# A change to a kernel

A Trainium2 kernel in raw Bass. Each change is traced through the code before it is run; then its result is given, and at the end why.

## The inputs

From the reference program:

~~~python
kernel_name = 'mk_seq_postln_d1_jaxref_r8_f2b1ae'
~~~

The reference program's inputs, by name, type and shape:

~~~text
L0_attn_hidden_states: float32 [2, 512, 512]
L0_attn_w_in: float32 [1284, 512]
L0_attn_conv_w: float32 [768, 4]
L0_attn_conv_b: float32 [768]
L0_attn_A_log: float32 [4]
L0_attn_D: float32 [4]
L0_attn_dt_bias: float32 [4]
L0_attn_w_out: float32 [512, 512]
L0_attn_ln1_w: float32 [512]
L0_attn_ln2_w: float32 [512]
L0_attn_gate_w: float32 [1792, 512]
L0_attn_up_w: float32 [1792, 512]
L0_attn_down_w: float32 [512, 1792]
L0_ffn_w_gate: float32 [1376, 512]
L0_ffn_w_up: float32 [1376, 512]
L0_ffn_w_down: float32 [512, 1376]
~~~

## The kernel

This version passes the check below. Parts that the changes do not touch are left out, as marked.

~~~python
from contextlib import ExitStack
import numpy as np
import concourse.bass as bass
from concourse import mybir
F32 = mybir.dt.float32
F32R = mybir.dt.float32r
BF16 = mybir.dt.bfloat16
FP8 = mybir.dt.float8e4
ALU = mybir.AluOpType
ACT = mybir.ActivationFunctionType
P = 128
NB, L, D = 2, 512, 512
KD = D // P
NC = L // P
NT = NB * NC
H = 4
NX = 2 + H
NZ = H
TAPS = 4
FM = 1792 // P
I = 1376
FF = -(-I // P)
NIN = (NX + NZ) // 2
EPS = 1e-5
RAW = 2 * KD * P
SCAN_ACT = 6
FILL = 8
NPRE = 11
def build_schedule():
    steps, loads = [], []
    def load(kind, *which):
        loads.append((kind, *which))
        return ("load", len(loads) - 1)
    def scan_parts(b):
        parts = []
# ... lines 36 to 50 left out
    parts = scan_parts(0)
# ... lines 52 to 62 stand in the diff
        if 2 <= j < NX + 2:
# ... lines 64 to 66 left out
        if j == NX + NZ - 2:
            steps.append(("dt", 1))
# ... lines 69 to 74 stand in the diff
        before, after, last = parts.pop(0)
        if j >= NX + NZ - 2:
            early, middle, _ = later.pop(0)
            before, after = before + early, after + middle
        convolve = j < NX and j % 2 == 1
        steps += before + ([("conv", 1, j - 1)] if convolve else []) + [("inproj", 1, j)] + after
        steps += ([("conv", 1, j)] if convolve else []) + last
        if j in (2, 4, 6):
# ... lines 83 to 114 stand in the diff
            steps += [("m1", f - 1), ("p4", f - 1)]
        if f + 1 < FM:
            steps.append(("gsplit", f + 1))
# ... lines 118 to 157 stand in the diff
        steps += between[:2]
# ... lines 159 to 197 stand in the diff
    for s in SCHEDULE:
        kind, at = s[0], s[1:]
# ... lines 200 to 205 left out
        elif kind in ("p6", "p3"):
# ... lines 207 to 213 left out
        elif kind in ("turn1", "ln1t", "scales", "dtturn"):
# ... lines 215 to 219 left out
        elif kind in ("outproj", "turn2", "ffndown"):
# ... lines 221 to 229 left out
def layer_kernel(nc, hidden, w_in, w_dt, conv_w, conv_b, a_log, d_skip, dt_bias, w_out, ln1_w, ln2_w,
                 w_gu, w_dn, f_gu, f_dn, out):
    with ExitStack() as ctx:
        def sb(name, shape, dt=F32, scope=ctx):
            return scope.enter_context(nc.sbuf_tensor(name, shape, dt))
        def sem(name):
            return ctx.enter_context(nc.semaphore(name))
        x = sb("x", [P, NT, D])
        xT_h = sb("xT_h", [P, KD, NB * L], F32R)
        xT_l = sb("xT_l", [P, KD, NB * L], F32R)
        raw = sb("raw", [P, RAW_SLOTS, RAW])
        ident = sb("ident", [P, P])
# ... lines 242 to 263 left out
        scl = sb("scl", [P, 16])
        sb("to_line", [P, FILL])
        turning = ExitStack()
        nrm = sb("nrm", [P, 2, D], F32, turning)
        turning.close()
        qtmp = sb("qtmp", [P, 2 * RAW], BF16)
        def overlay(*tiles):
            scope, end, made = ExitStack(), 0, []
            for name, offset, shape, dt in tiles:
                if offset > end:
                    sb(f"up_to_{name}", [P, (offset - end) // 4], F32, scope)
                made.append(sb(name, shape, dt, scope))
                end = offset + int(np.prod(shape[1:])) * {F32: 4, F32R: 4, BF16: 2, FP8: 1}[dt]
# ... lines 277 to 283 stand in the diff
            ("wout_h", 81920, [P, 2, RAW], F32R), ("wout_l", 90112, [P, 2, RAW], F32R),
            ("decay", 98304, [P, H * P], F32), ("ecs", 100352, [P, H * P], F32), ("xnbn", 102400, [P, 2 * P], F32),
            ("xs", 103424, [P, H * P], F32), ("state", 105472, [P, 2, H * P], F32), ("yt", 109568, [P, H * P], F32),
            ("yt_h", 111616, [P, H * P], F32R), ("yt_l", 113664, [P, H * P], F32R),
# ... lines 288 to 294 stand in the diff
            ("tT_h", 0, [P, 3, 2, L], F32R), ("tT_l", 12288, [P, 3, 2, L], F32R),
            ("alpha", 24576, [P, GA_SLOTS, 2, L], F32R), ("act", 36864, [P, FM, 2, L], F32),
# ... lines 297 to 304 stand in the diff
            ("q_dn", 110592, [P, FF, D], F32R))
        xbc, sz = (xbc0, xbc1), (sz0, sz1)
        psA = ctx.enter_context(nc.psum_tensor("psA", [P, 4, 512], F32))
        psB = ctx.enter_context(nc.psum_tensor("psB", [P, 4, 512], F32))
# ... lines 309 to 312 left out
        raw_loaded = [sem(f"raw_loaded{i}") for i in range(RAW_SLOTS)]
        high_ready = sem("high_ready")
        low_ready = sem("low_ready")
# ... lines 316 to 347 left out
        u_ready = sem("u_ready")
        acth_ready = sem("acth_ready")
        actl_ready = sem("actl_ready")
# ... lines 351 to 354 left out
        gb_high = sem("gb_high")
# ... lines 356 to 362 stand in the diff
        p_done = sem("p_done")
# ... lines 364 to 366 left out
        s12_ready = sem("s12_ready")
# ... lines 368 to 373 stand in the diff
        ln1_ready = sem("ln1_ready")
# ... lines 375 to 382 left out
        def bank_b(job):
            return psB[:, JOB_B[job] % 4, :]
        def freed_a(job):
            return a_free[JOB_A[job] % 4], JOB_A[job] // 4 + 1
        def freed_b(job):
            return b_free[JOB_B[job] % 4], JOB_B[job] // 4 + 1
        def done_a(job):
            return a_done, DONE_A.index(job) + 1
        def done_b(job):
            return b_done, DONE_B.index(job) + 1
        def done_p(kind, f):
            return p_done, PRODUCTS.index((kind, f)) + 1
        def bank_of(job):
            return bank_a(job) if job in JOB_A else bank_b(job)
        def freed(job):
# ... lines 398 to 403 stand in the diff
            return slice(c * P, (c + 1) * P)
        def load_number(*load):
            return LOADS.index(load)
        def split_count(*load):
# ... lines 408 to 439 stand in the diff
        NORMS = [s for s in SCHEDULE if s[0] in ("norm1", "outproj", "ln1", "ln2")]
# ... lines 441 to 460 left out
        def down_width(p):
            return RAW if 2 * p + 1 < FF else D
        block = ctx.enter_context(nc.Block())
        @block.sync
# ... lines 465 to 471 stand in the diff
            for t in range(2, NC):
# ... lines 473 to 479 left out
            for n, (kind, *at) in enumerate(LOADS):
# ... lines 481 to 487 stand in the diff
                    for t in range(NC, NT):
                        load_x(t)
                if n == 2:
                    sp.dma_start(ln2_sb[:], ln2_w.to_broadcast([P, D])).then_inc(ln2_loaded, 16)
# ... lines 492 to 496 left out
        def _(pool):
            chain = [0]
            def link(ins):
                chain[0] += 1
                ins.then_inc(pool_chain, 1)
                pool.wait_ge(pool_chain, chain[0])
# ... lines 503 to 529 left out
            def low_part_of_input(n):
                high, low = split_parts(n)
# ... lines 532 to 552 left out
            def up_to_query(t):
                b, c = t // NC, t % NC
                pool.wait_ge(dt_ready, b + 1)
                if t >= 1:
                    last = ((t - 1) // NC, (t - 1) % NC)
# ... lines 558 to 565 left out
                nc.gpsimd.tensor_tensor(heads(dt_until[:]), tri[:].unsqueeze(1).to_broadcast([P, H, P]),
                                        dtT[:, b, H * c:H * c + H].unsqueeze(2).to_broadcast([P, H, P]), ALU.mult)\
# ... lines 568 to 582 stand in the diff
                    low_parts_of_sums(at[0])
# ... lines 584 to 592 left out
                elif kind == "decay":
                    b, c = at
                    t = NC * b + c
                    if c < NC - 1:
# ... lines 597 to 599 left out
                        if i >= 1:
                            before = (b, c - 1) if c else (b - 1, NC - 2)
# ... lines 602 to 605 left out
                    if c > 0:
                        i = (NC - 1) * b + c - 1
                        pool.wait_ge(*freed_b(("csb", b, c)))
                        pool.wait_ge(xbc_ready, NX * (b + 1))
                        nc.gpsimd.tensor_tensor(heads(ecs[:]), heads(ecs[:]), xbc[b][:, 2:NX, chunk(c)], ALU.mult)\
                            .then_inc(cs_scaled, 1)
                    pool.wait_ge(*freed_b(("cb", b, c)))
                    pool.wait_ge(diag_ready, 1)
                    nc.gpsimd.tensor_tensor(decay[:], decay[:], diag_d[:], ALU.add).then_inc(att_ready, 1)
# ... lines 615 to 624 stand in the diff
                    pool.wait_ge(bn_ready, i + 1)
                    reciprocal_deviation(step, mv[:, i, 1:2], 1.0)
                elif kind == "inter":
# ... lines 628 to 630 left out
                    pool.wait_ge(*freed_a(("fu", b, f)))
                    nc.gpsimd.tensor_tensor(int_l[:, f, :], prod_t[:, n % 2, :], int_h[:, f, :].bitcast(F32),
                                            ALU.subtract).then_inc(int_ready, 1)
        @block.scalar
        def _(s):
            def prepare():
                s.wait_ge(consts_loaded, N_CONST)
                s.wait_ge(wdt_ready, 1)
                nc.scalar.activation(wdt[:, :, 0:H], wdt_raw[:], ACT.Copy).then_inc(wdt_ready, 1)
                nc.scalar.activation(aneg[:], alog_sb[:], ACT.Exp).then_inc(aexp_ready, 1)
# ... lines 641 to 654 stand in the diff
                    raw_arrived(s, n)
                    if what == "sumgu":
                        parts = [(slice(0, RAW // 2), f), (slice(RAW // 2, RAW), FF + f)]
                    else:
                        wide = down_width(f)
                        parts = [(slice(k, k + D), None) for k in range(0, wide, D)]
# ... lines 661 to 686 left out
                elif kind == "gsplit":
                    f = at[0]
                    if f >= 2:
                        s.wait_ge(*done_p("p3", f - 2))
# ... lines 691 to 694 left out
                elif kind == "norm1":
                    t = at[0]
                    s.wait_ge(x_loaded[t], 16)
                    nc.scalar.activation(xn[:, t, :], x[:, t, :], ACT.Square, accum_out=sq[:, t:t + 1])\
# ... lines 699 to 717 stand in the diff
                        nc.scalar.activation(xT_f[:, :, chunk(t)], bank_b(step).rearrange("p (k q) -> p k q", k=KD),
                                             ACT.Copy)
                    nc.scalar.activation(xT_h[:, :, chunk(t)], bank_b(step).rearrange("p (k q) -> p k q", k=KD),
                                         ACT.Copy).then_inc(xTh_ready, 1)
                elif kind == "dt":
                    b = at[0]
                    s.wait_ge(*done_a(("dt", b)))
                    nc.scalar.activation(nrm[0:2 * H, b, :], bank_a(("dt", b))[0:2 * H, :], ACT.Copy)\
                        .then_inc(freed_a(("dt", b))[0], 1)
# ... lines 727 to 732 left out
                elif kind == "inproj":
# ... lines 734 to 739 left out
                    else:
                        sem_free, _ = freed_a(job)
# ... lines 742 to 796 left out
                elif kind == "act":
                    b, f = at
                    n = FM * b + f
                    s.wait_ge(*(freed_b(("p5", f)) if b else freed_a(("p74", f))))
                    if n >= ACT_SLOTS:
                        s.wait_ge(*down_used(n - ACT_SLOTS))
                    else:
                        s.wait_ge(*done_p("p3", FM - 2 + n // 2))
                    nc.scalar.activation(act_hl[:, n % ACT_SLOTS, 0, :], act[:, f, b, :], ACT.Copy)\
                        .then_inc(acth_ready, 1)
                elif kind == "qcv":
                    f = at[0]
# ... lines 809 to 814 stand in the diff
                    job = ("fg", b, f)
                    s.wait_ge(*done_a(job))
                    if n >= 2:
                        s.wait_ge(*freed_a(("fu", (n - 2) // FF, (n - 2) % FF)))
                    nc.scalar.activation(gate_t[:, n % 2, :], bank_a(job), ACT.Copy).then_inc(freed_a(job)[0], 1)
# ... lines 820 to 825 left out
        def _(v):
            chain = [0]
            def link(ins):
                chain[0] += 1
                ins.then_inc(dve_chain, 1)
                v.wait_ge(dve_chain, chain[0])
            def turned(step):
# ... lines 833 to 841 left out
            for step in SCHEDULE:
                kind, at = step[0], step[1:]
                if kind == "norm1":
# ... lines 845 to 849 left out
                    nc.vector.scalar_tensor_tensor(out=xn[:, t, :], in0=x[:, t, :],
                                                   scalar=rstd[:, norm_number(step):norm_number(step) + 1],
# ... lines 852 to 874 stand in the diff
                    v.wait_ge(ga_high, f + 1)
                    raw_arrived(v, n)
# ... lines 877 to 889 left out
                elif kind == "load" and at[0] in INPROJ[:IN_ON_DVE]:
                    n = at[0]
                    high, low = split_parts(n)
# ... lines 893 to 896 left out
                elif kind == "dtturn":
# ... lines 898 to 902 left out
                    parts = bank_b(step)[:, 0:2 * NC * H].rearrange("p (c a h) -> p c a h", a=2, h=H)
# ... lines 904 to 928 left out
                elif kind == "conv" and at[1] < NX:
# ... lines 930 to 933 left out
                    for back in range(1, TAPS):
                        add = nc.vector.scalar_tensor_tensor(
# ... lines 936 to 983 left out
                elif kind == "outproj":
                    t = tile_of(step)
                    v.wait_ge(*done_b(step))
                    before = ("dtturn", t) if t < 2 else ("turn2", (t - 2) // NC, (t - 2) % NC)
# ... lines 988 to 1009 left out
                    nc.vector.tensor_tensor(v_t[:], bank_b(("p5", f)), u_t[:, f % 2, :], ALU.add).then_inc(v_ready, 1)
# ... lines 1011 to 1014 left out
                    nc.vector.tensor_tensor(bank_b(("p5", f)), bank_a(("p74", f)), v_t[:], ALU.add)\
# ... lines 1016 to 1021 left out
                elif kind == "m1":
# ... lines 1023 to 1025 left out
                    nc.vector.tensor_tensor(act[:, f, 1, :], bank_b(("p5", f)), c12[:], ALU.mult)\
                        .then_inc(freed_b(("p5", f))[0], 1)
                elif kind == "p4":
                    f = at[0]
                    job = ("p74", f)
                    v.wait_ge(*done_p("p4", f))
                    nc.vector.tensor_tensor(bank_a(job), bank_a(job), u_t[:, f % 2, :], ALU.add).then_inc(c21_ready, 1)
                    v.wait_ge(c21_ready, f + 1)
# ... lines 1034 to 1046 stand in the diff
                    edges = [0, FF, 2 * FF, 3 * FF]
                    for w in range(3):
                        nc.vector.tensor_reduce(scl[:, w:w + 1], totals[:, edges[w]:edges[w + 1]],
                                                mybir.AxisListType.X, ALU.add)\
                            .then_inc(dve_chain if w < 2 else freed_b(step)[0], 1)
                    chain[0] += 2
                    v.wait_ge(dve_chain, chain[0])
                    v.wait_ge(*freed_b(step))
                    link(nc.vector.tensor_scalar(scl[:, 3:6], scl[:, 0:3], 1.0 / (I * D), None, ALU.mult))
                    link(nc.vector.tensor_scalar(scl[:, 6:9], scl[:, 3:6], EPS, 0.5, ALU.add, ALU.mult))
# ... lines 1057 to 1090 stand in the diff
                    i = norm_number(("ln1", t))
# ... lines 1092 to 1094 left out
                elif kind == "ffn":
                    b, f = at
                    n = FF * b + f
                    v.wait_ge(*freed_a(("fg", b, f)))
# ... lines 1099 to 1120 left out
        def _(pe):
# ... lines 1122 to 1138 left out
            def product(ps, weights, moving, opens, low_weights):
                high, low = moving
# ... lines 1141 to 1157 left out
            def turn(step, tile):
                ps = open_b(step)
                for k in range(KD):
                    done = nc.tensor.transpose(ps[:, chunk(k)], tile[:, chunk(k)], ident[:])
                done.then_inc(b_done, 1)
# ... lines 1163 to 1175 stand in the diff
                    turn(step, nrm[:, t % 2, :])
# ... lines 1177 to 1179 left out
                elif kind == "dt":
                    b = at[0]
                    pe.wait_ge(xTh_ready, TURNS.index(("turn1", NC * b + NC - 1)) + 1)
# ... lines 1183 to 1199 left out
                elif kind == "inproj":
# ... lines 1201 to 1205 left out
                    cols = [slice(2 * P * k + P * (j % 2), 2 * P * k + P * (j % 2) + P) for k in range(KD)]
# ... lines 1207 to 1252 left out
                elif kind == "p1":
                    f = at[0]
                    if f == 0:
                        for c in range(NC):
                            pe.wait_ge(*freed_b(("turn2", 0, c)))
# ... lines 1258 to 1260 left out
                elif kind == "p2":
                    f = at[0]
                    pe.wait_ge(e_ready, f + 1)
                    pe.wait_ge(ga_low, f + 1)
# ... lines 1265 to 1271 stand in the diff
                    f = at[0]
# ... lines 1273 to 1278 stand in the diff
                    f = at[0]
                    product(open_a(("p3", f)), sum_weights(f, 1), moving_x(1, 2), True, None)
                elif kind == "p4":
# ... lines 1282 to 1284 left out
                    product(bank_a(("p74", f)), a22[:, f % A22_SLOTS], moving_t(2), False, None)
# ... lines 1286 to 1305 stand in the diff
                            last.then_inc(act_free, 1)
# ... lines 1307 to 1312 left out
                elif kind == "ffn":
                    b, f = at
                    pe.wait_ge(qcv_ready, f + 1)
                    for c in range(NC):
                        pe.wait_ge(*freed_b(("ln1t", NC * b + c)))
# ... lines 1318 to 1323 left out
                        done.then_inc(a_done, 1)
# ... lines 1325 to 1331 stand in the diff
                        done = nc.tensor.matmul(ps, int_l[:, f, chunk(c)], q_dn[:, f, :], start=False,
# ... lines 1333 to 1344 left out
def kernel(**inputs):
# ... lines 1346 to 1348 left out
    w_in = a["w_in"]
# ... lines 1350 to 1380 left out
~~~

## The check

Each version is built for the chip and then run in the instruction-level simulator with its race detector on. The run must end, and the outputs must be finite and agree with the reference within bounds. A version can fail by a data race, a semaphore race, a deadlock, NaN or inf, wrong values, a read of memory that it has not written, or a refusal by the build. The simulator fills memory that was never written with NaN and refuses most reads of bytes that still belong to an earlier tile. The race detector takes semaphore waits and drains, with what follows from them, as order. Queue order serves between TensorE's matmuls and transposes, except in the row-tile case below; on another engine it does not order a compute instruction's write after an earlier compute instruction's read, whatever the distance. It also counts as data races, when nothing orders them, two engines on one PSUM bank and 32-partition quadrant, reads included; two matmuls from different row tiles of one tiling mode into one bank and quadrant; and two Pool instructions in which different Q7 cores both read or both write the same 16 partitions, the cores being counted from each operand's start partition. A wait on an engine's compute instruction covers its earlier compute instructions. Most reads of SBUF or PSUM bytes last written under another tensor's name are refused, padding included.

## Change 1, to the kernel above

~~~diff
--- before.py
+++ after.py
@@ -52,11 +52,9 @@
     for j in range(NX + NZ):
         before, after, last = parts.pop(0) if j >= NX + NZ - 2 else ([], [], [])
         steps += before + [("inproj", 0, j)]
-        if j == 0:
-            steps.append(("dtturn", 0))
         if j in (0, 2):
             steps.append(load("in", 3 + j // 2))
-        if j == 4:
+        if j == 5:
             steps.append(("until", 0, 0))
         if 1 <= j <= NC:
             steps.append(("turn1", NC + j - 1))
@@ -69,6 +67,8 @@
         if j == NX + NZ - 1:
             steps.append(("dtturn", 1))
         steps += after + [("conv", 0, j)] + last
+        if j == 3:
+            steps.append(("dtturn", 0))
     sums = [("sumgu", f) for f in range(FF)] + [("sumdn", p) for p in range(FF // 2 + 1)]
     later = scan_parts(1)
     for j in range(NX + NZ):
@@ -83,32 +83,41 @@
             steps += [("silu", 1, j - 2), ("silu", 1, j - 1)]
         if j in (0, 1, 2, 3, 5, 7):
             steps.append(load(*sums.pop(0)))
-        if j == NX + NZ - 1:
-            steps.append(load("ga", 0))
+        if j >= NX + NZ - 2:
+            steps.append(load("ga", j - (NX + NZ - 2)))
         if j == NX:
             steps.append(("until", 1, 0))
     assert not parts
     for s in range(NX + NZ):
         before, after, last = later.pop(0)
-        steps.append(load("ga", s + 1))
         first, second = [("p1", s)], [("p2", s - 1)] if s >= 1 else []
-        if s == SCAN_ACT:
+        turned = [c for kind, *_, c in after if kind == "turn2"]
+        if s == NX + NZ - 1:
+            steps += before + after + first + [("thigh", NC - 1), ("tlow", NC - 1)] + second + [("gsplit", 0)]
+        elif s == SCAN_ACT:
             steps += before + second + after + first + last
-        elif s == NX + NZ - 1:
-            steps += before + after + first + [("tsplit", NC - 1)] + second
         else:
-            steps += before + first + after + second + last
+            steps += before + first
+            for step in after:
+                steps.append(step)
+                if step[0] == "turn2":
+                    steps.append(("thigh", step[2]))
+            steps += second + [("tlow", c) for c in turned] + last
+        if s + 2 < NPRE:
+            steps.append(load("ga", s + 2))
         if s in (0, 2, 4, 6):
             steps.append(load(*sums.pop(0)))
-        if ("outproj", 1, NC - 1) in after:
-            steps += [load("gb", 0), ("gsplit", 0)]
-        for step in after:
-            if step[0] == "turn2" and step[2] < NC - 1:
-                steps.append(("tsplit", step[2]))
-    steps += [load("gb", 1), ("p1", NPRE - 1), ("p2", NPRE - 2), ("p2", NPRE - 1)]
+        if s == NX + NZ - 2:
+            steps.append(load("gb", 0))
+    steps += [("p1", NPRE - 1), ("p2", NPRE - 2), load("gb", 1), ("p2", NPRE - 1)]
     assert not later and NPRE == NX + NZ + 1
     tern = [("qgu", f) for f in range(FF)] + [("qdn", p) for p in range(FF // 2 + 1)]
+    def ternary():
+        which = tern.pop(0)
+        halves = 1 if which == ("qdn", FF // 2) and FF % 2 else 2
+        return [load(*which)], [("quant", which, i) for i in range(halves)]
     filler = {1: NPRE, 3: NPRE + 1, 5: NPRE + 2}
+    halves = []
     for f in range(FM):
         steps.append(("p6", f))
         if f >= 1:
@@ -118,40 +127,42 @@
         if f + 2 < FM:
             steps.append(load("gb", f + 2))
         if f == FM - 1:
-            steps.append(load("dn", 0, 0))
+            steps.append(load("dn", 0))
         if f + 1 in filler:
             steps.append(load("ga", filler[f + 1]))
         steps.append(("p5", f))
+        if f == FM - 1:
+            steps += [("act", 0, 0), ("act", 0, 1)]
         if f in filler:
             steps.append(("p1", filler[f]))
         steps.append(("p7", f))
         if f < NPRE:
             steps.append(("silu0", f))
-        if sums:
-            steps.append(load(*sums.pop(0)))
         steps.append(("p3", f))
         if f in filler:
             steps.append(("p2", filler[f]))
         if sums:
             steps.append(load(*sums.pop(0)))
-        if f == 4:
+        if f == 7:
             steps.append(("scales",))
-        if f in (5, 7, 9, 11):
-            steps.append(load(*tern.pop(0)))
-    steps += [("act", 0, 0), ("act", 0, 1), ("p4", FM - 1), load("dn", 0, 1), ("m1", FM - 1)]
+        if f in (8, 10, 12):
+            loads_now, halves = ternary()
+            steps += loads_now
+        if f >= 8:
+            steps.append(halves.pop(0))
+    steps += [("p4", FM - 1), load("dn", 1), ("m1", FM - 1)]
     for f in range(FM):
-        if f % 2 == 0:
-            p = f // 2 + 2
-            steps.append(load("dn", 0, p) if p < FM // 2 else load("dn", 1, p - FM // 2))
+        if f % 2 == 0 and f // 2 + 2 < FM // 2:
+            steps.append(load("dn", f // 2 + 2))
         steps.append(("act", 0, f + 2) if f + 2 < FM else ("act", 1, f + 2 - FM))
         steps.append(("down", 0, f))
-        if f in (1, 4, 7, 9, 12):
-            steps.append(load(*tern.pop(0)))
-    between = [("ln1", 0), ("ln1", 1), ("ln1x", 0), ("ln1", 2), ("ln1x", 1), ("ln1t", 0), ("ln1", 3), ("ln1x", 2),
-               ("ln1t", 1), ("ln1x", 3), ("ln1t", 2), ("ln1t", 3)]
+        if f % 2 == 0:
+            loads_now, halves = ternary()
+            steps += loads_now
+        steps.append(halves.pop(0))
+    between = [("ln1a", 0), ("ln1", 0), ("ln1a", 1), ("ln1", 1), ("ln1x", 0), ("ln1a", 2), ("ln1", 2), ("ln1x", 1),
+               ("ln1t", 0), ("ln1a", 3), ("ln1", 3), ("ln1x", 2), ("ln1t", 1), ("ln1x", 3), ("ln1t", 2), ("ln1t", 3)]
     for f in range(FM):
-        if f % 2 == 0 and f // 2 + 2 < FM // 2:
-            steps.append(load("dn", 1, f // 2 + 2))
         if f + 2 < FM:
             steps.append(("act", 1, f + 2))
         steps.append(("down", 1, f))
@@ -159,39 +170,48 @@
         between = between[2:]
         if f >= FM - FF:
             steps.append(("qcv", f - (FM - FF)))
-        if f in (5, 8):
-            steps.append(load(*tern.pop(0)))
-    between = [("ln1", 4), ("ln1", 5), ("ln1", 6), ("ln1", 7), ("ln1x", 4), ("ln1x", 5), ("ln1t", 4), ("ln1x", 6),
-               ("ln1t", 5), ("ln1x", 7), ("ln1t", 6), ("ln1t", 7)]
+        if f in (4, 6, 8, 10, 12):
+            loads_now, halves = ternary()
+            steps += loads_now
+        if f >= 4:
+            steps.append(halves.pop(0))
+    between = [("ln1a", 4), ("ln1a", 5), ("ln1", 4), ("ln1a", 6), ("ln1a", 7), ("ln1", 5), ("ln1x", 4), ("ln1", 6),
+               ("ln1x", 5), ("ln1t", 4), ("ln1", 7), ("ln1x", 6), ("ln1t", 5), ("ln1x", 7), ("ln1t", 6), ("ln1t", 7)]
+    dn_wide = list(range(FF // 2 + 1))
     for b in range(NB):
         for f in range(FF):
             if b == 0:
                 steps += between[:2]
                 between = between[2:]
             steps.append(("ffn", b, f))
+            if b == 0 and f in (1, 2, 3, 5, 7, 9):
+                steps.append(("qcvdn", dn_wide.pop(0)))
             if f >= 1:
                 steps.append(("inter", b, f - 1))
-            if tern and f in (3, 4, 6, 7, 9, 10):
-                steps.append(load(*tern.pop(0)))
+            if tern and f in (2, 4):
+                loads_now, halves = ternary()
+                steps += loads_now
+            if b == 0 and halves:
+                steps.append(halves.pop(0))
         steps.append(("inter", b, FF - 1))
         for c in range(NC):
             steps.append(("ffndown", b, c))
             if c >= 1:
                 steps.append(("ln2", b, c - 1))
         steps.append(("ln2", b, NC - 1))
-    assert not (sums or tern or between or parts)
+    assert not (sums or tern or between or parts or dn_wide or halves)
     return steps, loads
 SCHEDULE, LOADS = build_schedule()
 RAW_SLOTS = 3
-WST_SLOTS = 3
+DN_EARLY = 9
 GA_SLOTS = 3
 A22_SLOTS = 3
 ACT_SLOTS = 4
-WARM_UP = 14
+WARM_UP = 30
+KEEP_WARM = {1: 11, 2: 8, 3: 9}
 IN_ON_DVE = 2
 INPROJ = [n for n, w in enumerate(LOADS) if w[0] == "in"]
 SPLITS = [n for n, w in enumerate(LOADS) if w[0] in ("out", "dn")]
-STREAMED = [n for n in SPLITS if LOADS[n][0] == "dn"]
 PRODUCTS = [s for s in SCHEDULE if s[0] in ("p1", "p2", "p3", "p4", "p5", "p6", "p7")]
 def psum_jobs():
     a, b = [], []
@@ -277,7 +297,7 @@
             scope.close()
             return made
         (win_h, win_l, xbc0, sz0, xbc1, sz1, wout_h, wout_l, decay, ecs, xnbn, xs, state, yt, yt_h, yt_l, diag_d,
-         dt_until, tri, strict, until_h, until_l, xT_f, t_f, b_s, ln2_sb) = overlay(
+         dt_until, tri, strict, until_h, until_l, xT_f, t_f, ln2_sb) = overlay(
             ("win_h", 0, [P, NIN, RAW], F32R), ("win_l", 20480, [P, NIN, RAW], F32R),
             ("xbc0", 40960, [P, NX, L], F32), ("sz0", 53248, [P, NZ, L], F32),
             ("xbc1", 61440, [P, NX, L], F32), ("sz1", 73728, [P, NZ, L], F32),
@@ -288,7 +308,7 @@
             ("diag_d", 115712, [P, H * P], F32), ("dt_until", 117760, [P, H * P], F32), ("tri", 119808, [P, P], BF16),
             ("strict", 120064, [P, P], F32R), ("until_h", 120576, [P, H * P], F32R),
             ("until_l", 122624, [P, H * P], F32R), ("xT_f", 126720, [P, KD, L], F32),
-            ("t_f", 134912, [P, 3, 2, P], F32), ("b_s", 137984, [P, KD, P], F32), ("ln2_sb", 140032, [P, D], F32))
+            ("t_f", 134912, [P, 4, 2, P], F32), ("ln2_sb", 140032, [P, D], F32))
         xn, ln1_sb, wdt = overlay(("xn", 61440, [P, NT, D], F32), ("ln1_sb", 77824, [P, D], F32),
                                   ("wdt", 79872, [P, KD, P], F32R))
         tT_h, tT_l, alpha, act, beta, a22, wsum, u_t, v_t, c12, q8 = overlay(
@@ -297,8 +317,9 @@
             ("beta", 94208, [P, 2, 2, RAW], F32R), ("a22", 110592, [P, A22_SLOTS, 2, 2 * P], F32R),
             ("wsum", 116736, [P, 2, RAW], F32), ("u_t", 124928, [P, 2, L], F32), ("v_t", 129024, [P, L], F32),
             ("c12", 131072, [P, L], F32), ("q8", 133120, [P, FF, RAW], FP8))
-        wst, act_hl = overlay(("wst", 8192, [P, WST_SLOTS, 2, RAW], F32R),
-                              ("act_hl", 94208, [P, ACT_SLOTS, 2, L], F32R))
+        dn_early, act_hl, dn_late = overlay(("dn_early", 0, [P, DN_EARLY, 2, D], F32R),
+                                            ("act_hl", 94208, [P, ACT_SLOTS, 2, L], F32R),
+                                            ("dn_late", 110592, [P, FM - DN_EARLY, 2, D], F32R))
         gate_t, prod_t, int_l, q_gu, int_h, q_dn = overlay(
             ("gate_t", 0, [P, 2, L], F32), ("prod_t", 4096, [P, 2, L], F32), ("int_l", 8192, [P, FF, L], F32R),
             ("q_gu", 36864, [P, FF, RAW], F32R), ("int_h", 81920, [P, FF, L], F32R),
@@ -356,7 +377,6 @@
         gb_low = sem("gb_low")
         a22_high = sem("a22_high")
         a22_low = sem("a22_low")
-        bs_ready = sem("bs_ready")
         t_ready = sem("t_ready")
         t_high = sem("t_high")
         t_low = sem("t_low")
@@ -368,6 +388,7 @@
         c21_ready = sem("c21_ready")
         silu0_ready = sem("silu0_ready")
         qcv_ready = sem("qcv_ready")
+        qdn_ready = sem("qdn_ready")
         sum_ready = sem("sum_ready")
         tern_ready = sem("tern_ready")
         bn_ready = sem("bn_ready")
@@ -398,6 +419,8 @@
             return freed_a(job) if job in JOB_A else freed_b(job)
         def completed(job):
             return done_a(job) if job in JOB_A else done_b(job)
+        def turned_b1(c):
+            return bank_b(("turn2", 1, c)).rearrange("p (k q) -> p k q", k=KD)
         def heads(tile):
             return tile.rearrange("p (h q) -> p h q", h=H)
         def chunk(c):
@@ -408,32 +431,39 @@
             return SPLITS.index(load_number(*load)) + 1
         def in_split(i):
             return (in_low_ready, i + 1) if i < IN_ON_DVE else (in_low_late, i + 1 - IN_ON_DVE)
-        def dn_slot(i):
-            return (i + 2) % WST_SLOTS
-        def streamed(*load):
-            slot = dn_slot(STREAMED.index(load_number(*load)))
-            return wst[:, slot, 0, :], wst[:, slot, 1, :]
+        def dn_place(f):
+            if f >= DN_EARLY:
+                return dn_late, f - DN_EARLY
+            return dn_early, (f + 6) % 8 if f < 8 else f
+        def dn_tile(f):
+            tile, slot = dn_place(f)
+            return tile[:, slot, 0, :], tile[:, slot, 1, :]
+        def dn_parts(p):
+            (tile, slot), (other, _) = dn_place(2 * p), dn_place(2 * p + 1)
+            if tile is other:
+                return [(slice(0, RAW), tile[:, slot:slot + 2, 0, :], tile[:, slot:slot + 2, 1, :])]
+            return [(slice(0, D), tile[:, slot:slot + 1, 0, :], tile[:, slot:slot + 1, 1, :]),
+                    (slice(D, RAW), other[:, 0:1, 0, :], other[:, 0:1, 1, :])]
+        def dn_place_free(p):
+            if p == 0:
+                return done_p("p2", FM - 1)
+            if p == 1:
+                return done_p("p5", FM - 1)
+            return freed_a(("p74", FM - 1))
+        def by_tile(columns):
+            return columns.rearrange("p (t d) -> p t d", d=D)
         def raw_arrived(eng, n):
             eng.wait_ge(raw_loaded[n % RAW_SLOTS], 16 * (n // RAW_SLOTS + 1))
         def split_parts(n):
             kind, *at = LOADS[n]
             if kind == "in":
                 return win_h[:, at[0], :], win_l[:, at[0], :]
-            if kind == "out":
-                return wout_h[:, at[0], :], wout_l[:, at[0], :]
-            return streamed(kind, *at)
+            return wout_h[:, at[0], :], wout_l[:, at[0], :]
         def down_used(n):
             b, f = divmod(n, FM)
             if f == FM - 1:
                 return completed(("down", b, NC - 1))
             return act_free, (FM - 1) * b + f + 1
-        def slot_free(i):
-            if i == 0:
-                return done_p("p2", FM - 1)
-            if i < WST_SLOTS:
-                return done_p("p4", FM - 1)
-            kind, b, p = LOADS[STREAMED[i - WST_SLOTS]]
-            return down_used(FM * b + 2 * p + 1)
         TERN = [n for n, w in enumerate(LOADS) if w[0] in ("qgu", "qdn")]
         SUMS = [n for n, w in enumerate(LOADS) if w[0] in ("sumgu", "sumdn")]
         TURNS = [s for s in SCHEDULE if s[0] in ("turn1", "ln1t") or s[:2] == ("turn2", 0)]
@@ -465,7 +495,7 @@
         def _(sp):
             def load_x(t):
                 sp.dma_start(x[:, t, :], hidden[t]).then_inc(x_loaded[t], 16)
-            sources = {"in": w_in, "out": w_out, "ga": w_gu, "gb": w_gu, "sumgu": f_gu, "qgu": f_gu, "sumdn": f_dn, "qdn": f_dn}
+            sources = {"in": w_in, "out": w_out, "ga": w_gu, "gb": w_gu, "dn": w_dn, "sumgu": f_gu, "qgu": f_gu, "sumdn": f_dn, "qdn": f_dn}
             load_x(0)
             load_x(1)
             sp.dma_start(ln1_sb[:], ln1_w.to_broadcast([P, D])).then_inc(ln1_loaded, 16)
@@ -481,7 +511,7 @@
                 if n >= RAW_SLOTS:
                     for used in raw_used(n - RAW_SLOTS):
                         sp.wait_ge(*used)
-                src = w_dn[at[1]] if kind == "dn" else sources[kind][at[0]]
+                src = sources[kind][at[0]]
                 wide = down_width(at[0]) if kind in ("sumdn", "qdn") else KD * P if kind == "ga" else RAW
                 sp.dma_start(raw[:, n % RAW_SLOTS, 0:wide], src[:, 0:wide]).then_inc(raw_loaded[n % RAW_SLOTS], 16)
                 if n == 1:
@@ -568,15 +598,28 @@
                     .then_inc(dt_until_ready, 1)
             for step in SCHEDULE:
                 kind, at = step[0], step[1:]
-                if kind == "load" and at[0] in SPLITS:
+                if kind == "load" and LOADS[at[0]][0] == "out":
                     n = at[0]
                     high, low = split_parts(n)
                     pool.wait_ge(high_ready, SPLITS.index(n) + 1)
                     raw_arrived(pool, n)
-                    if n in STREAMED:
-                        pool.wait_ge(*slot_free(STREAMED.index(n)))
                     nc.gpsimd.tensor_tensor(low, raw[:, n % RAW_SLOTS, :], high.bitcast(F32), ALU.subtract)\
                         .then_inc(low_ready, 1)
+                elif kind == "load" and LOADS[at[0]][0] == "dn":
+                    n = at[0]
+                    pool.wait_ge(high_ready, SPLITS.index(n) + 1)
+                    raw_arrived(pool, n)
+                    for cols, high, low in dn_parts(LOADS[n][1]):
+                        last = nc.gpsimd.tensor_tensor(low, by_tile(raw[:, n % RAW_SLOTS, cols]), high.bitcast(F32),
+                                                       ALU.subtract)
+                    last.then_inc(low_ready, 1)
+                elif kind == "act":
+                    b, f = at
+                    n = FM * b + f
+                    pool.wait_ge(acth_ready, n + 1)
+                    high, low = act_hl[:, n % ACT_SLOTS, 0, :], act_hl[:, n % ACT_SLOTS, 1, :]
+                    nc.gpsimd.tensor_tensor(low, act[:, f, b, :], high.bitcast(F32), ALU.subtract)\
+                        .then_inc(actl_ready, 1)
                 elif kind == "load" and LOADS[at[0]][0] == "gb":
                     weight_sums(at[0])
                 elif kind == "gsplit":
@@ -615,10 +658,10 @@
                 elif kind == "outproj":
                     t = tile_of(step)
                     i = NT + t
+                    pool.wait_ge(*freed_b(step))
+                    nc.gpsimd.tensor_tensor(x[:, t, :], x[:, t, :], nrm[:, t % 2, :], ALU.add).then_inc(u_ready, 1)
                     pool.wait_ge(sq_ready, i + 1)
                     reciprocal_deviation(step, sq[:, i:i + 1], 1.0 / D)
-                    pool.wait_ge(*freed_b(step))
-                    nc.gpsimd.tensor_tensor(x[:, t, :], x[:, t, :], nrm[:, t % 2, :], ALU.add).then_inc(u_ready, 1)
                 elif kind in ("ln1", "ln2"):
                     t = tile_of(step)
                     i = t if kind == "ln1" else NT + t
@@ -641,14 +684,19 @@
             sums = 0
             for step in SCHEDULE:
                 kind, at = step[0], step[1:]
-                if kind == "load" and at[0] in INPROJ + SPLITS:
+                if kind == "load" and LOADS[at[0]][0] in ("in", "out"):
                     n = at[0]
                     high, _ = split_parts(n)
                     raw_arrived(s, n)
-                    if n in STREAMED:
-                        s.wait_ge(*slot_free(STREAMED.index(n)))
                     nc.scalar.activation(high, raw[:, n % RAW_SLOTS, :], ACT.Copy)\
                         .then_inc(in_high_ready if n in INPROJ else high_ready, 1)
+                elif kind == "load" and LOADS[at[0]][0] == "dn":
+                    n = at[0]
+                    raw_arrived(s, n)
+                    s.wait_ge(*dn_place_free(LOADS[n][1]))
+                    for cols, high, _ in dn_parts(LOADS[n][1]):
+                        last = nc.scalar.activation(high, by_tile(raw[:, n % RAW_SLOTS, cols]), ACT.Copy)
+                    last.then_inc(high_ready, 1)
                 elif kind == "load" and LOADS[at[0]][0] in ("sumgu", "sumdn"):
                     n = at[0]
                     what, f = LOADS[n]
@@ -699,19 +747,15 @@
                         .then_inc(sq_ready, 1)
                 elif kind == "prepare":
                     prepare()
-                elif kind == "turn2" and at[0] == 1:
-                    c = at[1]
-                    s.wait_ge(*done_b(step))
-                    if c >= 1:
-                        s.wait_ge(t_low, c)
-                    nc.scalar.activation(b_s[:], bank_b(step).rearrange("p (k q) -> p k q", k=KD), ACT.Copy)\
-                        .then_inc(bs_ready, 1)
-                elif kind == "tsplit":
+                elif kind == "thigh":
                     c = at[0]
-                    s.wait_ge(t_ready, c + 1)
-                    nc.scalar.activation(xT_h[:, :, chunk(NC + c)], b_s[:], ACT.Copy)
-                    nc.scalar.activation(tT_h[:, :, :, chunk(c)], t_f[:], ACT.Copy).then_inc(t_high, 1)
-                elif kind in ("turn1", "turn2", "ln1t"):
+                    s.wait_ge(t_ready, 2 * c + 1)
+                    nc.scalar.activation(tT_h[:, 0:2, :, chunk(c)], t_f[:, 0:2], ACT.Copy).then_inc(t_high, 1)
+                    s.wait_ge(t_ready, 2 * c + 2)
+                    nc.scalar.activation(xT_h[:, 0:2, chunk(NC + c)], t_f[:, 3], ACT.Copy)
+                    nc.scalar.activation(xT_h[:, 2:4, chunk(NC + c)], turned_b1(c)[:, 2:4, :], ACT.Copy)
+                    nc.scalar.activation(tT_h[:, 2, :, chunk(c)], t_f[:, 2], ACT.Copy).then_inc(t_high, 1)
+                elif kind in ("turn1", "ln1t") or step[:2] == ("turn2", 0):
                     t = tile_of(step)
                     s.wait_ge(*done_b(step))
                     if kind == "turn2":
@@ -809,6 +853,12 @@
                     s.wait_ge(tern_ready, [LOADS[n] for n in TERN].index(("qgu", f)) + 1)
                     s.wait_ge(actl_ready, FM + f + 1)
                     nc.scalar.activation(q_gu[:, f, :], q8[:, f, :], ACT.Copy).then_inc(qcv_ready, 1)
+                elif kind == "qcvdn":
+                    p = at[0]
+                    s.wait_ge(*completed(("down", NB - 1, NC - 1)))
+                    s.wait_ge(tern_ready, [LOADS[n] for n in TERN].index(("qdn", p)) + 1)
+                    nc.scalar.activation(q_dn[:, 2 * p:2 * p + down_width(p) // D, :],
+                                         by_tile(q8[:, p, 0:down_width(p)]), ACT.Copy).then_inc(qdn_ready, 1)
                 elif kind == "ffn":
                     b, f = at
                     n = FF * b + f
@@ -852,23 +902,28 @@
                                                    in1=ln1_sb[:], op0=ALU.mult, op1=ALU.mult).then_inc(nrm_ready, 1)
                 elif kind == "turn2" and at[0] == 1:
                     c = at[1]
-                    turned_b1 = bank_b(step).rearrange("p (k q) -> p k q", k=KD)
-                    v.wait_ge(bs_ready, c + 1)
-                    link(nc.vector.tensor_tensor(t_f[:, 0], turned_b1[:, 0:2, :], xT_f[:, 0:2, chunk(c)],
-                                                 ALU.subtract))
-                    nc.vector.tensor_tensor(b_s[:, 0:2, :], turned_b1[:, 2:4, :], b_s[:, 0:2, :], ALU.subtract)
-                    nc.vector.tensor_tensor(t_f[:, 1], turned_b1[:, 2:4, :], t_f[:, 0], ALU.subtract)\
-                        .then_inc(freed_b(step)[0], 1)
-                    v.wait_ge(*freed_b(step))
+                    b12, b22 = turned_b1(c)[:, 0:2, :], turned_b1(c)[:, 2:4, :]
+                    v.wait_ge(*done_b(step))
+                    link(nc.vector.tensor_tensor(t_f[:, 0], b12, xT_f[:, 0:2, chunk(c)], ALU.subtract))
+                    nc.vector.tensor_tensor(t_f[:, 1], b22, t_f[:, 0], ALU.subtract).then_inc(t_ready, 1)
+                    v.wait_ge(t_ready, 2 * c + 1)
+                    nc.vector.tensor_tensor(t_f[:, 3], t_f[:, 1], xT_f[:, 0:2, chunk(c)], ALU.subtract)
                     nc.vector.tensor_tensor(t_f[:, 2], xT_f[:, 2:4, chunk(c)], t_f[:, 1], ALU.subtract)\
                         .then_inc(t_ready, 1)
-                elif kind == "tsplit":
+                elif kind == "tlow":
                     c = at[0]
-                    v.wait_ge(t_high, c + 1)
-                    nc.vector.tensor_tensor(xT_l[:, :, chunk(NC + c)], b_s[:], xT_h[:, :, chunk(NC + c)].bitcast(F32),
-                                            ALU.subtract)
-                    nc.vector.tensor_tensor(tT_l[:, :, :, chunk(c)], t_f[:], tT_h[:, :, :, chunk(c)].bitcast(F32),
-                                            ALU.subtract).then_inc(t_low, 1)
+                    v.wait_ge(t_high, 2 * c + 1)
+                    nc.vector.tensor_tensor(tT_l[:, 0:2, :, chunk(c)], t_f[:, 0:2],
+                                            tT_h[:, 0:2, :, chunk(c)].bitcast(F32), ALU.subtract).then_inc(t_low, 1)
+                    v.wait_ge(t_high, 2 * c + 2)
+                    nc.vector.tensor_tensor(xT_l[:, 0:2, chunk(NC + c)], t_f[:, 3],
+                                            xT_h[:, 0:2, chunk(NC + c)].bitcast(F32), ALU.subtract)
+                    job = ("turn2", 1, c)
+                    nc.vector.tensor_tensor(xT_l[:, 2:4, chunk(NC + c)], turned_b1(c)[:, 2:4, :],
+                                            xT_h[:, 2:4, chunk(NC + c)].bitcast(F32), ALU.subtract)\
+                        .then_inc(freed_b(job)[0], 1)
+                    nc.vector.tensor_tensor(tT_l[:, 2, :, chunk(c)], t_f[:, 2],
+                                            tT_h[:, 2, :, chunk(c)].bitcast(F32), ALU.subtract).then_inc(t_low, 1)
                 elif kind == "load" and LOADS[at[0]][0] == "ga":
                     n = at[0]
                     f = LOADS[n][1]
@@ -1034,13 +1089,6 @@
                     v.wait_ge(*((silu0_ready, f + 1) if f < NPRE else freed(("al", f))))
                     nc.vector.tensor_tensor(act[:, f, 0, :], bank_a(job), act[:, f, 0, :], ALU.mult)\
                         .then_inc(freed_a(job)[0], 1)
-                elif kind == "act":
-                    b, f = at
-                    n = FM * b + f
-                    v.wait_ge(acth_ready, n + 1)
-                    high, low = act_hl[:, n % ACT_SLOTS, 0, :], act_hl[:, n % ACT_SLOTS, 1, :]
-                    nc.vector.tensor_tensor(low, act[:, f, b, :], high.bitcast(F32), ALU.subtract)\
-                        .then_inc(actl_ready, 1)
                 elif kind == "scales":
                     v.wait_ge(*done_b(step))
                     totals = bank_b(step)
@@ -1057,34 +1105,32 @@
                     link(nc.vector.tensor_scalar(scl[:, 9:12], scl[:, 6:9], -1.0, None, ALU.mult))
                     link(nc.vector.tensor_tensor(scl[:, 12:13], scl[:, 3:4], scl[:, 4:5], ALU.mult))
                     link(nc.vector.tensor_tensor(scl[:, 13:14], scl[:, 12:13], scl[:, 5:6], ALU.mult))
-                elif kind == "load" and LOADS[at[0]][0] in ("qgu", "qdn"):
-                    n = at[0]
-                    what, f = LOADS[n]
+                elif kind == "quant":
+                    (what, f), half = at
+                    n = LOADS.index((what, f))
+                    cols = slice(half * D, (half + 1) * D)
+                    w = half if what == "qgu" else 2
                     raw_arrived(v, n)
                     if n == TERN[0]:
                         v.wait_ge(*done_b(("turn2", NB - 1, NC - 1)))
-                    if what == "qgu":
-                        parts = [(slice(0, RAW // 2), 0, q8[:, f, 0:RAW // 2]),
-                                 (slice(RAW // 2, RAW), 1, q8[:, f, RAW // 2:RAW])]
-                    else:
-                        parts = [(slice(k, k + D), 2, q_dn[:, 2 * f + k // D, :]) for k in range(0, down_width(f), D)]
-                    for cols, w, _ in parts:
-                        link(nc.vector.tensor_scalar(qtmp[:, cols], raw[:, n % RAW_SLOTS, cols],
-                                                     scl[:, 9 + w:10 + w], None, ALU.is_lt))
-                    for i, (cols, w, to) in enumerate(parts):
-                        last = nc.vector.scalar_tensor_tensor(
-                            out=to, in0=raw[:, n % RAW_SLOTS, cols], scalar=scl[:, 6 + w:7 + w], in1=qtmp[:, cols],
-                            op0=ALU.is_gt, op1=ALU.subtract, saturate=False)
-                        if i < len(parts) - 1:
-                            link(last)
-                    last.then_inc(tern_ready, 1)
-                elif kind == "ln1":
+                    if what == "qdn":
+                        v.wait_ge(qcv_ready, f + 1)
+                    link(nc.vector.tensor_scalar(qtmp[:, cols], raw[:, n % RAW_SLOTS, cols], scl[:, 9 + w:10 + w], None,
+                                                 ALU.is_lt))
+                    last = nc.vector.scalar_tensor_tensor(
+                        out=q8[:, f, cols], in0=raw[:, n % RAW_SLOTS, cols], scalar=scl[:, 6 + w:7 + w],
+                        in1=qtmp[:, cols], op0=ALU.is_gt, op1=ALU.subtract, saturate=False)
+                    if half == 1 or down_width(f) == D and what == "qdn":
+                        last.then_inc(tern_ready, 1)
+                elif kind == "ln1a":
                     t = at[0]
                     job = ("down", t // NC, t % NC)
                     v.wait_ge(*completed(job))
                     v.wait_ge(u_ready, t + 1)
                     nc.vector.tensor_tensor(x[:, t, :], bank_of(job), x[:, t, :], ALU.add).then_inc(freed(job)[0], 1)
-                    v.wait_ge(*freed(job))
+                elif kind == "ln1":
+                    t = at[0]
+                    v.wait_ge(*freed(("down", t // NC, t % NC)))
                     statistics(t, t)
                 elif kind == "ln1x":
                     t = at[0]
@@ -1163,13 +1209,16 @@
             def seq(tile, k, b):
                 return tile[:, k, b * L:(b + 1) * L]
             pe.wait_ge(consts_ready, 1)
-            for _ in range(WARM_UP):
-                nc.tensor.transpose(psB[:, 3, 0:P], ident[:], ident[:])
+            def keep_warm(n):
+                for _ in range(n):
+                    nc.tensor.transpose(psA[:, 3, 0:P], ident[:], ident[:])
+            keep_warm(WARM_UP)
             for step in SCHEDULE:
                 kind, at = step[0], step[1:]
                 if kind == "turn1":
                     pe.wait_ge(nrm_ready, at[0] + 1)
                     turn(step, xn[:, at[0], :])
+                    keep_warm(KEEP_WARM.get(at[0], 0))
                 elif kind == "turn2":
                     t = tile_of(step)
                     pe.wait_ge(nrm_ready, NT + t + 1)
@@ -1265,7 +1314,7 @@
                     product(bank_of(("al", f)), alpha[:, f % GA_SLOTS, :, 2 * P:4 * P], moving_x(0, 2), False, None)
                 elif kind == "p6":
                     f = at[0]
-                    pe.wait_ge(t_low, NC)
+                    pe.wait_ge(t_low, 2 * NC - 1)
                     pe.wait_ge(gb_low, 2 * f + 1)
                     product(open_a(("p6", f)), sum_weights(f, 2), moving_t(1), True, None)
                 elif kind == "p5":
@@ -1273,6 +1322,7 @@
                     product(open_b(("p5", f)), sum_weights(f, 3), moving_t(0), True, None)
                 elif kind == "p7":
                     f = at[0]
+                    pe.wait_ge(t_low, 2 * NC)
                     pe.wait_ge(gb_low, 2 * f + 2)
                     product(open_a(("p74", f)), sum_weights(f, 0), moving_x(1, 0), True, None)
                 elif kind == "p3":
@@ -1286,20 +1336,19 @@
                 elif kind == "down":
                     b, f = at
                     n = FM * b + f
-                    pe.wait_ge(high_ready, split_count("dn", b, f // 2))
+                    pe.wait_ge(high_ready, split_count("dn", f // 2))
                     pe.wait_ge(actl_ready, n + 1)
-                    high, low = streamed("dn", b, f // 2)
-                    cols = slice(D * (f % 2), D * (f % 2) + D)
+                    high, low = dn_tile(f)
                     act_high = [act_hl[:, n % ACT_SLOTS, 0, chunk(c)] for c in range(NC)]
                     act_low = [act_hl[:, n % ACT_SLOTS, 1, chunk(c)] for c in range(NC)]
                     for c in range(NC):
                         job = ("down", b, c)
                         ps = bank_of(job) if f else open_a(job) if b else open_b(job)
-                        nc.tensor.matmul(ps, act_high[c], high[:, cols], start=f == 0, stop=False)
+                        nc.tensor.matmul(ps, act_high[c], high, start=f == 0, stop=False)
                         if c == 0:
-                            pe.wait_ge(low_ready, split_count("dn", b, f // 2))
-                        nc.tensor.matmul(ps, act_high[c], low[:, cols], start=False, stop=False)
-                        last = nc.tensor.matmul(ps, act_low[c], high[:, cols], start=False, stop=f == FM - 1)
+                            pe.wait_ge(low_ready, split_count("dn", f // 2))
+                        nc.tensor.matmul(ps, act_high[c], low, start=False, stop=False)
+                        last = nc.tensor.matmul(ps, act_low[c], high, start=False, stop=f == FM - 1)
                         if f == FM - 1:
                             last.then_inc(a_done if b else b_done, 1)
                         elif c == NC - 1:
@@ -1325,7 +1374,7 @@
                 elif kind == "ffndown":
                     b, c = at
                     ps = open_b(step)
-                    pe.wait_ge(tern_ready, len(TERN))
+                    pe.wait_ge(qdn_ready, FF // 2 + 1)
                     for f in range(FF):
                         pe.wait_ge(int_ready, FF * b + f + 1)
                         nc.tensor.matmul(ps, int_h[:, f, chunk(c)], q_dn[:, f, :], start=f == 0, stop=False)
~~~

### Trace

1. Hunks in order.
 - Schedule: `dtturn 0` moves to j==3 and `until 0 0` to j==5; `ga` and `gb` loads are shifted; `tsplit` becomes `thigh`/`tlow`; sums go one per f; `quant` halves, `ln1a` and `qcvdn` are new; `dn` is loaded once instead of once per batch.
 - Constants: DN_EARLY 9, WARM_UP 30, KEEP_WARM.
 - Tiles: b_s is gone, t_f has 4 parts, and wst becomes dn_early and dn_late. Semaphores: bs_ready is gone, qdn_ready is new.
 - Helpers dn_place, dn_parts, dn_place_free and turned_b1; sync source "dn".
 - Pool: separate dn split, `act` low part, outproj order. Scalar: dn high, thigh, qcvdn. Vector: turn2, tlow, quant, ln1a. PE: keep_warm on psA bank 3, t_low counts, dn_tile, qdn_ready.

2. Space. t_f is 4·2·128·4 = 4096 bytes, 134912 to 139008, below ln2_sb at 140032. dn_early is 9·4096 = 36864 bytes from 0. act_hl ends at 110592, where dn_late starts, and dn_late ends at 131072. None exceeds an earlier overlay's extent.

3. Do the warm-up transposes hit a live bank? They write `psA[:, 3, 0:P]` after turn1 t = 1, 2, 3. `dt` needs the turn of tile NC-1 = 3, and the j loop adds turns 4 to 7, absent from KEEP_WARM. Later users of bank 3 are opened by PE behind these, and TensorE keeps queue order.

4. turn2 algebra. Old b_s[0:2] was b22-b12. Now t_f0 = b12-a, t_f1 = b22-b12+a and t_f3 = t_f1-a = b22-b12. t_f2 is unchanged, and the old b_s[2:4] = b22 is read from the bank. `link` covers t_f0; `v.wait_ge(t_ready, 2 * c + 1)` covers t_f1. Each instruction has at most one PSUM input.

5. Do Scalar and Vector meet on the turn2 bank? For c=0, Vector reads it in its first two instructions (t_ready 1). Scalar reads it only after t_ready 2. Vector returns after t_high 2, carried by an instruction behind Scalar's bank read, and then releases the bank. For c=3 the values are 7 and 8. The PSUM page of the Trainium skill makes even read against read on one bank and quadrant a collision; these waits keep them apart.

6. Is t_f reused too soon? turn2 c+1 rewrites t_f after tlow c, which waited for both Scalar increments. Vector's own reads in tlow c also need cover: turn2 c+1 waits for `done_b(step)`, behind PE's `nrm_ready`, incremented after the next outproj on Vector. The exact placement depends on scan_parts, left out; the visible insertion puts tlow in the same s as its turn2. If a turn2 stood in s=6, its thigh would be missing. The printed lines do not place one there.

7. Product counts. p6 waits `t_low` 7, which covers tT parts 0 and 1 of chunk 3; p5 uses part 0. p7 waits 8, covering xT and part 2 before p3 and p4. The first and last trips agree.

8. ga ring: ga s+2 goes to slot (s+2)%3, that of p2 s-1, which precedes the load in every branch. ga 0 and 1 move to j = 8, 9; their slots lie over win_l[1] and win_l[2], last used by inproj 3 and 5 of batch 1. Their exact waits are left out. gb 0 is at s=8, where its sums land over scan constants; weight_sums is left out too.

9. dn places. p0 gets slots 6, 7 (24576 to 32768, alpha 0 and 1) after p2 13. p1 gets slots 0, 1 (0 to 8192, tT_h parts 0 and 1) after p5 13, with p6 earlier in PE order. p2 and later wait `freed_a(("p74", FM - 1))`, after the last p4 and Vector's last reads of u_t and v_t. p4 is split: f=8 in dn_early 8, f=9 in dn_late 0, matching `dn_tile`. p6 ends in dn_late 3, 4. Pool increments low_ready on its last part, and PE waits for it before reading low.

10. Does ffn overwrite dn_early early? gate_t at 0 is written after done_a of fg 0 0, queued on PE behind down 1 13, so all reads are finished. q_dn at 110592 is written after `completed(("down", NB - 1, NC - 1))`.

11. `act` on Pool: Scalar waits down_used, or p3 12 for n = 0, 1 and p3 13 for n = 2, 3, before acth_ready; Pool follows it. Slots 0 and 1 are beta slot 0, whose last f is 12. qcv f overwrites act[f] after actl_ready FM+f+1, so Pool's read is finished. GpSimd touches only SBUF here.

12. Counts. 17 sums: 6 + 4 + 7, empty at f=6; scales is at f=7. 17 ternary loads: 3 at f = 8, 10, 12; 7 in down 0; 5 in down 1; 2 in ffn. Halves are 6, 14, 10, and 2 + 1. Each pop finds one. qcvdn 0 to 5 sit at f = 1, 2, 3, 5, 7, 9, and qcvdn 4 and 5 are behind the quants of qdn 4 (f = 2, 3) and 5 (f = 4).

13. Quant hazards. The half 0 result is not linked, but half 1's `link` waits over it; the next load's half 0 link likewise covers half 1's read of qtmp. qdn p rewrites q8 after `qcv_ready` p+1: qdn 0 is at f=6, qcv 0 at f=3; qdn 3 is at f=12, qcv 3 at f=6. tern_ready rises once per load, and qdn 5 gets its increment from `down_width(f) == D`. The values -1, 0, 1 fit fp8. By f=8 Vector has waited on products that waited on t_low, so q8 over t_f is ordered.

14. ln1a waits `completed(job)` and u_ready, and ln1 waits `freed` before its statistics. Pool's outproj add now precedes rstd, so Vector's use of rstd also covers Pool's read of nrm. dtturn 0 at j==3 still precedes `until 0 0` at j==5.

15. Weighing. No printed line leaves an access open. The riskiest new access is Scalar's read of the turn2 bank beside Vector's, closed by `s.wait_ge(t_ready, 2 * c + 2)` and `v.wait_ge(t_high, 2 * c + 2)`. What remains is in left-out lines: scan_parts, weight_sums, raw_used. The forecast is that the version passes.

Verdict before the run: it passes the check (chance of passing: 77 in 100).

### Result

The version deadlocked.

~~~text
DeadlockException: Deadlock detected!
simulate(): machine quiescent with 24 timeline(s) still parked — deadlock:
  core 0 I-1571: parked on SemWait { wait: SyncWait { sync_type: semaphore, id: 126, ant_name: Some("a_done"), wait_mode: sem_ge_imm, wait_value: Some(31), wait_reg: None }, receive_overhead_ns: 4 }
  core 0 I-232: parked on SemWait { wait: SyncWait { sync_type: semaphore, id: 183, ant_name: Some("out_ready"), wait_mode: sem_ge_imm, wait_value: Some(1), wait_reg: None }, receive_overhead_ns: 0 }
  core 0 I-2682: parked on SemWait { wait: SyncWait { sync_type: semaphore, id: 126, ant_name: Some("a_done"), wait_mode: sem_ge_imm, wait_value: Some(30), wait_reg: None }, receive_overhead_ns: 7 }
  core 0 I-4979: parked on SemWait { wait: SyncWait { sync_type: semaphore, id: 130, ant_name: Some("a_free2"), wait_mode: sem_ge_imm, wait_value: Some(20), wait_reg: None }, receive_overhead_ns: 29 }
[cut]
~~~

## Trying a fix

The message parks one timeline on `a_done` 30, one on 31 and one on `a_free2` 20. The numbers fit a count from printed lines, likely complete because the filling of `DONE_A` is left out: 2 `dt`, 20 `inproj` and 4 `down` of batch 1 give 26. Then fg 0 0 is 27, fu 0 0 is 28, fg 0 1 is 29, fu 0 1 is 30 and fg 0 2 is 31. `down` of batch 1 fills all four banks of `psA`. The fg and fu jobs of ffn 0 0 and 0 1 need them back, and only `ln1a` 4 to 7 frees them. `steps += between[:2]` gives ffn 0 1 only `("ln1", 4), ("ln1a", 6)`, so `("ln1a", 7)` follows it. PE waits for the last bank, while Vector waits in ffn 0 1 for fu 0 1. The new `between` set this off. A repair must put all four `ln1a` steps before ffn 0 1. The batch 0 list holds no such cycle: its banks go to `ln1t`, behind their `ln1a`.

~~~diff
--- before.py
+++ after.py
@@ -176,5 +176,5 @@
         if f >= 4:
             steps.append(halves.pop(0))
-    between = [("ln1a", 4), ("ln1a", 5), ("ln1", 4), ("ln1a", 6), ("ln1a", 7), ("ln1", 5), ("ln1x", 4), ("ln1", 6),
+    between = [("ln1a", 4), ("ln1a", 5), ("ln1a", 6), ("ln1a", 7), ("ln1", 4), ("ln1", 5), ("ln1x", 4), ("ln1", 6),
                ("ln1x", 5), ("ln1t", 4), ("ln1", 7), ("ln1x", 6), ("ln1t", 5), ("ln1x", 7), ("ln1t", 6), ("ln1t", 7)]
     dn_wide = list(range(FF // 2 + 1))
~~~

The first two pairs now hold `ln1a` 4 to 7, so Vector frees every batch 1 `down` bank before it waits in ffn 0 1. The list keeps 16 entries, and the order of the `ln1` steps is unchanged, so norm numbers stay. `ln1` 4 still follows its `ln1a` and precedes `ln1x` 4. The remaining risk is a race or wrong value in the ffn part, which the deadlock kept from running; the printed waits on `q_dn` and `int_l` argue against one. Chance of passing: 86 in 100.

The patched version passed the check.

The run confirms that with `("ln1a", 7)` ahead of ffn 0 1 the version ends, with no race reported and right values; it was not run on a chip. The patch cures the fault and adds no wait. It gives up having `ln1` 4 ahead of `ln1a` 6 on Vector. That Vector waits in ffn 0 1 for fu 0 1 was taken from left-out lines, though the try states it flatly.

## Why change 1 failed

The deciding rule comes from the code: a wait holds everything later in its engine's program, and four banks serve eight jobs, `down` of batch 1 and the `fg` and `fu` of the first two `ffn` steps. The original kernel was protected by `("ln1", 6), ("ln1", 7)` in the pair before ffn 0 1, each step freeing its bank. A chip would hang too (not run): the waits are real semaphores, and the Trainium skill calls VectorE's queue strict FIFO.

The trace in hindsight. Step 14 stopped short. Its sentence "ln1a waits `completed(job)` and u_ready, and ln1 waits `freed` before its statistics." is true, but it checks only what `ln1a` and `ln1` themselves wait for. The new list was never laid against the `ffn` steps that need the released banks. Step 12 counted the pops of `halves` but not those of `between`.

The printed code showed the danger, even with Vector's wait for `fu` left out: `steps += between[:2]` before each `ffn`, four psA banks indexed by `% 4`, `down 1` opened in A, and `fg` and `fu` both in A. In the new list `ln1a 7` is the fifth entry, so it lands after `ffn 0 1`; in the old list `ln1 7` was the fourth.

Step 15's "No printed line leaves an access open" looked at accesses alone and so missed a cycle. Its "What remains is in left-out lines: scan_parts, weight_sums, raw_used" was false, since the fault was in the printed order of `between`, and so the forecast of a pass was wrong. The counts of step 12 (17 sums, 17 ternary loads, 33 halves) hold on recount.

To carry over. When a step that frees a PSUM bank is split or moved in a shared step list, expand the list and check that each release stands, on its own engine, before the first step there that waits for a product needing that bank, or for one queued behind such a product.
